# A change to a kernel

A Trainium2 kernel in Tile for eight cores. Each change is traced through the code before it is run; then its result is given, and at the end why.

## The inputs

From the reference program:

~~~python
kernel_name = 'mk_seq_preln_d1_jaxref_r8_727b3c'
_drawn_inputs = setup_float32
def setup_float32(seed: int=0):
    np.random.seed(seed)
    _w = jnp.asarray
    def _L0_attn_setup():
        import jax, jax.numpy as jnp
        import numpy as np
        EMBED_DIM = 128
        NUM_HEADS = 16
        HEAD_DIM = EMBED_DIM // NUM_HEADS
        FEATURE_EPS = 1e-06
        DEN_EPS = 1e-06
        key = jax.random.key(0)
        k_x, k_qw, k_qb, k_ow, k_ob = jax.random.split(key, 5)
        b, l = (2, 256)
        x = jax.random.normal(k_x, (b, l, EMBED_DIM), dtype=jnp.float32)
        s = 1.0 / np.sqrt(EMBED_DIM)
        qkv_w = jax.random.uniform(k_qw, (3 * EMBED_DIM, EMBED_DIM), minval=-s, maxval=s, dtype=jnp.float32)
        qkv_b = jax.random.uniform(k_qb, (3 * EMBED_DIM,), minval=-s, maxval=s, dtype=jnp.float32)
        out_w = jax.random.uniform(k_ow, (EMBED_DIM, EMBED_DIM), minval=-s, maxval=s, dtype=jnp.float32)
        out_b = jax.random.uniform(k_ob, (EMBED_DIM,), minval=-s, maxval=s, dtype=jnp.float32)
        return {'x': x, 'qkv_w': qkv_w, 'qkv_b': qkv_b, 'out_w': out_w, 'out_b': out_b}
    _L0_attn_in = _L0_attn_setup()
    def _L0_ffn_setup():
        import jax, jax.numpy as jnp
        import numpy as np
        B, S, D, E, K = (4, 256, 128, 8, 2)
        H = 4 * D
        key = jax.random.key(0)
        k0, k1, k2, k3 = jax.random.split(key, 4)
        x = jax.random.normal(k0, (B, S, D), dtype=jnp.float32)
        router_w = jax.random.normal(k1, (E, D), dtype=jnp.float32) * 0.02
        w1 = jax.random.normal(k2, (E, H, D), dtype=jnp.float32) * 0.02
        w2 = jax.random.normal(k3, (E, D, H), dtype=jnp.float32) * 0.02
        return {'x': x, 'router_w': router_w, 'w1': w1, 'w2': w2}
    _L0_ffn_in = _L0_ffn_setup()
    _d = {'L0_attn_x': _L0_attn_in['x'], 'L0_attn_qkv_w': _L0_attn_in['qkv_w'], 'L0_attn_qkv_b': _L0_attn_in['qkv_b'], 'L0_attn_out_w': _L0_attn_in['out_w'], 'L0_attn_out_b': _L0_attn_in['out_b'], 'L0_ffn_router_w': _L0_ffn_in['router_w'], 'L0_ffn_w1': _L0_ffn_in['w1'], 'L0_ffn_w2': _L0_ffn_in['w2']}
    _x0 = _d['L0_attn_x']
    _d['L0_attn_x'] = jax.random.normal(jax.random.fold_in(jax.random.key(0), 1), (4, 512, 128), dtype=_x0.dtype)
    del _x0
    return _d
def setup_float32(seed=0):
    import zlib
    import numpy as np
    out = dict(_drawn_inputs(seed))
    spreads = {}
    factors = {'L0_ffn_router_w': 5.241, 'L0_ffn_w1': 4.622, 'L0_ffn_w2': 4.574}
    for name, (base, spread) in spreads.items():
        noise = np.random.default_rng([zlib.crc32(name.encode()), seed]).standard_normal(out[name].shape)
        drawn = base * np.exp(spread * noise) if base else spread * noise
        out[name] = jnp.asarray(drawn.astype(out[name].dtype))
    for name, factor in factors.items():
        out[name] = (out[name] * factor).astype(out[name].dtype)
    return out
def setup_inputs():
    return {k: jnp.asarray(v).astype(jnp.bfloat16) for k, v in setup_float32(0).items()}
~~~

## The kernel

This version passes the check below.

~~~python
import numpy as np
import ml_dtypes
from concourse import mybir, bass
from concourse.libnrt import (
    PhysicalAddress,
    get_dma_mask_from_physical,
    logical_to_physical_core_id,
    TRN2_NUM_CORES_PER_NODE as NODE,
)
from concourse.kernels.custom_comms.operand import DstId, remote_transfer
BF = mybir.dt.bfloat16
F32 = mybir.dt.float32
ALU = mybir.AluOpType
ACTF = mybir.ActivationFunctionType
GROUPS = [list(range(8))]
def input_shard_spec():
    return {
        "L0_attn_x": (("core_a", "core_b"), None, None),
        "L0_ffn_w1": (("core_a", "core_b", "hbm"), None, None),
        "L0_ffn_w2": (("core_a", "core_b", "hbm"), None, None),
    }
def _consts():
    p = np.arange(128)
    ident = np.eye(128, dtype=np.float32)
    neg = np.where(p[:, None] > p[None, :], -1e30, 0.0)
    keep = np.where(p[:, None] > p[None, :], 0.0, 1.0)
    blk = ((p // 8)[:, None, None] == np.arange(16)[None, :, None]).astype(np.float32)
    blk = np.repeat(blk, 9, axis=2).reshape(128, 144)
    both = np.concatenate([np.zeros_like(blk), blk], axis=1)
    c = np.concatenate([ident, neg, keep, both], axis=1)
    return c.astype(ml_dtypes.bfloat16)
def kernel(tc, ins, outs):
    nc = tc.nc
    x, qkv_w, qkv_b = ins["L0_attn_x"], ins["L0_attn_qkv_w"], ins["L0_attn_qkv_b"]
    out_w, out_b = ins["L0_attn_out_w"], ins["L0_attn_out_b"]
    rw, w1, w2 = ins["L0_ffn_router_w"], ins["L0_ffn_w1"], ins["L0_ffn_w2"]
    out = outs[0]
    ctab = nc.inline_tensor(_consts(), name="ctab")
    par_v = nc.vector.snap(nc.vector.partition_id() % 2)
    par_p = nc.gpsimd.snap(nc.gpsimd.partition_id() % 2)
    with (
        tc.sbuf_pool(name="sb", bufs=1) as sb,
        tc.sbuf_pool(name="rot", bufs=2) as rot,
        tc.sbuf_pool(name="hid", bufs=3) as hid,
        tc.psum_pool(name="ps", bufs=1) as psm,
        tc.manual_schedule(),
    ):
        def T(name, shape, dt=BF):
            return sb.tile(shape, dt, name=name)
        count = iter(range(1000))
        def P(bank, shape, dt=F32):
            return psm.tile(shape, dt, name=f"p{next(count)}", offset=int(2048 * bank))
        x_sb = T("x_sb", [128, 4, 128])
        cst = T("cst", [128, 672])
        w1n = T("w1n", [128, 4, 128])
        wqn = T("wqn", [128, 3, 128])
        won = T("won", [128, 128])
        w2n = T("w2n", [128, 512])
        bias = T("bias", [128, 512])
        rwn = T("rwn", [8, 128])
        biasq = T("biasq", [128, 544])
        wqm = T("wqm", [128, 544])
        epsk = T("epsk", [128, 128])
        ones = T("ones", [128, 512])
        half = T("half", [128, 4], F32)
        nc.gpsimd.memset(bias[:], 0.0)
        nc.gpsimd.memset(bias[32:33, 0:256], 1e-6)
        nc.gpsimd.memset(biasq[:], 0.0)
        nc.vector.memset(ones[:], 1.0)
        nc.vector.memset(half[:], -0.5)
        nc.vector.memset(wqm[:], 0.0)
        nc.vector.memset(epsk[:], 1e-6)
        nc.sync.dma_start(out=x_sb[:], in_=x[0].rearrange("(t p) d -> p t d", p=128))
        nc.scalar.dma_start(out=cst[:], in_=ctab[:, :])
        nc.sync.dma_start(out=bias[0:1, 0:384], in_=qkv_b[:].unsqueeze(0))
        nc.scalar.dma_start(out=wqn[:], in_=qkv_w.rearrange("(p s) e -> p s e", s=3))
        nc.sync.dma_start(out=w1n[:], in_=w1[0].rearrange("(p c) d -> p c d", c=4))
        nc.sync.dma_start(out=w2n[:], in_=w2[0])
        nc.sync.dma_start(out=won[:], in_=out_w[:, :])
        nc.sync.dma_start(out=bias[0:1, 384:512], in_=out_b[:].unsqueeze(0))
        nc.sync.dma_start(out=rwn[:], in_=rw[:, :])
        gath = [nc.dram_tensor(f"gath{t}", [1024, 128], BF) for t in range(2)]
        ident = cst[:, 0:128]
        neg = cst[:, 128:256]
        keep = cst[:, 256:384]
        blkpair = cst[:, 384:672]
        blk = cst[:, 528:672]
        warm = T("warm", [128, 1], F32)
        identf = T("identf", [8, 8], F32)
        vx = [T(f"vx{i}", [128, n, 16, 9]) for i, n in enumerate((1, 1, 2))]
        nc.scalar.activation(warm[:], half[:, 0:1], ACTF.Gelu)
        for v in vx:
            nc.gpsimd.memset(v[:, :, :, 8:9], 1.0)
        w1t_me = T("w1t_me", [128, 4, 128])
        w2o = T("w2o", [128, 4, 128])
        w1t = T("w1t", [128, 8, 512])
        w2t = T("w2t", [128, 8, 512])
        wqt = T("wqt", [128, 384])
        rsum = T("rsum", [8, 1], F32)
        rwc = T("rwc", [8, 128], F32)
        rwt = T("rwt", [128, 8], F32)
        x_own = T("x_own", [128, 2, 128])
        st = T("st", [128, 4, 6], F32)
        mv = T("mv", [128, 4, 2], F32)
        ve = [T(f"ve{i}", [128, n], F32) for i, n in enumerate((1, 1, 2))]
        rstd = [T(f"rstd{i}", [128, n], F32) for i, n in enumerate((1, 1, 2))]
        keepe = T("keepe", [128, 128])
        ks = [T(f"ks{t}", [128, 16, 4], F32) for t in range(2)]
        kv1 = [T(f"kv1{t}", [128, 16, 9]) for t in range(2)]
        xn = [T(f"xn{i}", [128, n, 128]) for i, n in enumerate((1, 1, 2))]
        xnt = [T(f"xnt{i}", [128, n, 128]) for i, n in enumerate((1, 1, 3))]
        wot = xnt[2][:, 2, :]
        qk = [T(f"qk{t}", [128, 3, 128]) for t in range(2)]
        qr = [T(f"qr{t}", [128, 4, 128]) for t in range(2)]
        kpre = T("kpre", [128, 2, 128])
        kvm = T("kvm", [128, 2, 144])
        xn2t = T("xn2t", [128, 2, 128])
        res = [T(f"res{t}", [128, 128]) for t in range(2)]
        sc = [T(f"sc{t}", [128, 4, 4, 128]) for t in range(2)]
        def big(slot):
            return P(2 * slot, [128, 2, 4, 128])
        def fill(p, n, width=512):
            for _ in range(n):
                nc.tensor.matmul(p[:, 0].rearrange("p h q -> p (h q)")[:, 0:width], ones[:, 0:128], ones[:, 0:width],
                                 start=True, stop=True)
        def src(s):
            if s < 2:
                return x_sb[:, bass.ds(par_v * 2 + s, 1), :].rearrange("p o d -> p (o d)")
            return x_sb[:, s - 2, :]
        def bn(s):
            nc.vector.bn_stats(st[:, s, :], src(s))
        def aggr(s):
            nc.vector.bn_aggr(mv[:, s, :], st[:, s, :])
        def vee(i):
            lo, n = (0, 1, 2)[i], (1, 1, 2)[i]
            nc.vector.tensor_scalar(ve[i][:], mv[:, lo:lo + n, 1], 1e-5, None, op0=ALU.add)
            nc.gpsimd.tensor_tensor(rstd[i][:], ve[i][:], half[:, 0:n], ALU.pow)
        def norm(s):
            i, j = (s, 0) if s < 2 else (2, s - 2)
            nc.vector.tensor_scalar(xn[i][:, j, :], src(s), mv[:, s, 0:1], rstd[i][:, j:j + 1],
                                    op0=ALU.subtract, op1=ALU.mult)
        def xtrans(i):
            n = 1 if i < 2 else 2
            pt = P((5, 5, 4)[i], [128, n + (i == 2), 128], BF)
            for j in range(n):
                nc.tensor.transpose(pt[:, j, :], xn[i][:, j, :], ident)
            if i == 2:
                nc.tensor.transpose(pt[:, 2, :], won[:], ident)
            return pt
        pqk, pqr = {}, {}
        def headplanes(ap):
            return ap.rearrange("e (a x) -> e a x", a=4)[:, :, 0:128].rearrange("e a (g r) -> e a g r", g=4)[:, :, :, 0:8]
        def byhead(ap):
            return ap.rearrange("e (g a r) -> e a g r", g=4, a=4)
        def mm(out, l, r, start, stop):
            nc.tensor.matmul(out, l, r, start=start, stop=stop, skip_group_check=True)
        def bias_qk(t, n):
            mm(pqk[t][:, 0, :], bias[:, 0:128], ones[:, 0:128], True, False)
            mm(pqk[t][:, 1, :], bias[:, 128:256], ones[:, 0:128], False, False)
            mm(pqk[t][:, 2:2 + n, :], ones[:, 0:128],
               bias[:, 128:128 + 128 * n].rearrange("p (s f) -> p s f", s=n), False, False)
        def bias_qr(t):
            for a in range(4):
                mm(pqr[t][:, a, :], biasq[:, a * 128:a * 128 + 128], ones[:, 0:128], a == 0, False)
        def proj_qk(t, n):
            xt = xnt[t][:, 0, :]
            mm(pqk[t][:, 0, :], wqt[:, 0:128], xt, False, False)
            mm(pqk[t][:, 1, :], wqt[:, 128:256], xt, False, False)
            mm(pqk[t][:, 2:2 + n, :], xt, wqt[:, 128:128 + 128 * n].rearrange("p (s f) -> p s f", s=n), False, True)
        def proj_qr(t):
            for a in range(4):
                mm(pqr[t][:, a, :], wqm[:, a * 128:a * 128 + 128], xnt[t][:, 0, :], False, a == 3)
        def proj_v(t, p):
            mm(p[:, 0, :], ones[:, 0:128], bias[:, 256:384], True, False)
            mm(p[:, 0, :], xnt[t][:, 0, :], wqt[:, 256:384], False, True)
        def bias_pre():
            pqk["p"] = P(4, [128, 2, 2, 128])
            for j in range(2):
                mm(pqk["p"][:, j], ones[:, 0:128], bias[:, 128:384].rearrange("p (s f) -> p s f", s=2), j == 0, False)
        def proj_pre():
            for j in range(2):
                mm(pqk["p"][:, j], xnt[2][:, j, :], wqt[:, 128:384].rearrange("p (s f) -> p s f", s=2), False, j == 1)
        def qkevac(t):
            nc.vector.tensor_scalar(qk[t][:], pqk[t][:, 0:3], 1e-6, None, op0=ALU.max)
        def vevac(i, p):
            nc.scalar.activation(vx[i][:, :, :, 0:8], p.rearrange("p s (h e) -> p s h e", h=16), ACTF.Copy)
        def vslot(t):
            return vx[t][:, 0].rearrange("p h e -> p (h e)")
        def qrevac(t):
            nc.scalar.activation(qr[t][:], pqr[t][:], ACTF.Relu)
        def mask(p):
            for g2 in range(2):
                nc.tensor.matmul(p[:, g2], ident, neg.unsqueeze(1).broadcast_to([128, 4, 128]),
                                 start=True, stop=False)
        def sc_main(t, half_, p, first):
            for g2 in range(2):
                r = slice(32 * (half_ * 2 + g2), 32 * (half_ * 2 + g2) + 32)
                nc.tensor.matmul(p[:, g2], qk[t][r, 1, :], qr[t][r, :, :], start=first, stop=True)
        def eps_rows(t):
            k = qk[t][:, 2, :].rearrange("p (h e) -> p h e", h=16)
            for n in (4, 2, 1):
                a = ks[t][:, :, 0:n]
                nc.gpsimd.tensor_tensor(a, k[:, :, 0:n], k[:, :, n:2 * n], ALU.add)
                k = a
            nc.gpsimd.tensor_tensor(kv1[t][:], vx[t][:, 0], ks[t][:, :, 0:1].broadcast_to([128, 16, 9]), ALU.mult)
        def sc_act(t, half_, p):
            nc.scalar.activation(sc[t][:, half_ * 2:half_ * 2 + 2].rearrange("p g h q -> p (g h q)"),
                                 p[:].rearrange("p g h q -> p (g h q)"), ACTF.Relu)
        def sc_dve(t, half_, p):
            nc.vector.tensor_tensor(sc[t][:, half_ * 2:half_ * 2 + 2].rearrange("p g h q -> p (g h) q"),
                                    p[:].rearrange("p g h q -> p (g h) q"),
                                    keep.unsqueeze(1).broadcast_to([128, 8, 128]), ALU.mult)
        def state(z):
            ps = P((4, 4)[z], [128, 144])
            if z == 0:
                for s in range(2):
                    v = vx[2][:, s].rearrange("p h e -> p (h e)")
                    nc.tensor.matmul(ps[:], epsk[:], v, start=(s == 0), stop=False)
                    nc.tensor.matmul(ps[:], kpre[:, s, :], v, start=False, stop=(s == 1))
            else:
                nc.tensor.matmul(ps[:], qk[0][:, 2, :], vslot(0), start=True, stop=True)
            m = blk if z else blkpair[:, bass.ds(par_v * 144, 144)]
            nc.vector.tensor_tensor(kvm[:, z, :], ps[:], m, ALU.mult)
        pav = [None, None]
        def av(t, lo=0, hi=16):
            first = pav[t] is None
            if first:
                pav[t] = P((6, 4)[t], [128, 16, 9])
            for h in range(lo, hi):
                nc.tensor.matmul(pav[t][:, h, :], sc[t][:, h // 4, h % 4, :], vx[t][:, 0, h, :],
                                 start=(first and h == lo), stop=False, skip_group_check=True)
        def av_state(t):
            paf = pav[t][:].rearrange("p h e -> p (h e)")
            nc.tensor.matmul(paf, keepe[:], kv1[t][:].rearrange("p h e -> p (h e)"), start=False, stop=False,
                             skip_group_check=True)
            for z in range(t + 1):
                nc.tensor.matmul(paf, qk[t][:, 0, :], kvm[:, z, :], start=False, stop=(z == t),
                                 skip_group_check=True)
        at = [None, None]
        att = [None, None]
        rec = [None, None]
        def quot_a(t):
            rec[t] = rot.tile([128, 16], F32, name="rec")
            nc.vector.reciprocal(rec[t][:], pav[t][:, :, 8])
        def quot_b(t):
            at[t] = rot.tile([128, 16, 8], BF, name="at")
            nc.vector.scalar_tensor_tensor(at[t][:], rec[t][:].unsqueeze(2).broadcast_to([128, 16, 8]), 1e6,
                                           pav[t][:, :, 0:8], op0=ALU.min, op1=ALU.mult)
        px = [None, None]
        pxt = [None, None]
        def attrans(t):
            pt = P((5, 5)[t], [128, 128], BF)
            nc.tensor.transpose(pt[:], at[t][:].rearrange("p h e -> p (h e)"), ident)
            att[t] = rot.tile([128, 128], BF, name="att")
            nc.vector.tensor_copy(out=att[t][:], in_=pt[:])
        def resid(t):
            px[t] = P((7, 4)[t], [128, 128])
            nc.tensor.matmul(px[t][:], ident, x_own[:, t, :], start=True, stop=False)
            nc.tensor.matmul(px[t][:], ones[:, 0:128], bias[:, 384:512], start=False, stop=False)
        def oproj(t):
            nc.tensor.matmul(px[t][:], att[t][:], wot, start=False, stop=True)
        accs = [None, None]
        rs2 = [None, None]
        mv2 = [None, None]
        x2s = [None, None]
        def ln2a(t):
            st2 = rot.tile([128, 6], F32, name="st2")
            mv2[t] = rot.tile([128, 2], F32, name="mv2")
            ve2 = rot.tile([128, 1], F32, name="ve2")
            rs2[t] = rot.tile([128, 1], F32, name="rs2")
            nc.vector.bn_stats(st2[:], px[t][:])
            nc.vector.bn_aggr(mv2[t][:], st2[:])
            nc.vector.tensor_scalar(ve2[:], mv2[t][:, 1:2], 1e-5, None, op0=ALU.add)
            nc.gpsimd.tensor_tensor(rs2[t][:], ve2[:], half[:, 0:1], ALU.pow)
        def ln2b(t):
            x2 = rot.tile([128, 128], BF, name="x2")
            nc.vector.tensor_scalar(x2[:], px[t][:], mv2[t][:, 0:1], rs2[t][:], op0=ALU.subtract, op1=ALU.mult)
            x2s[t] = x2
        def ln2c(t):
            pt = P((5, 5)[t], [128, 128], BF)
            nc.tensor.transpose(pt[:], x2s[t][:], ident)
            nc.vector.tensor_copy(out=xn2t[:, t, :], in_=pt[:])
        def acc_init(t):
            accs[t] = rot.tile([128, 128], F32, name="acc")
            nc.scalar.activation(accs[t][:], px[t][:], ACTF.Copy)
        x1t = [None, None]
        def x1tr(t):
            p = P((6, 5)[t], [128, 128])
            nc.tensor.matmul(p[:], x_own[:, t, :], ident, start=True, stop=False)
            nc.tensor.matmul(p[:], bias[:, 384:512], ones[:, 0:128], start=False, stop=False)
            nc.tensor.matmul(p[:], wot, att[t][:], start=False, stop=True)
            x1t[t] = rot.tile([128, 128], F32, name="x1t")
            nc.scalar.activation(x1t[t][:], p[:], ACTF.Copy)
        us = [None, None]
        def logits(t):
            us[t] = P((6, 5)[t], [128, 8])
            nc.tensor.matmul(us[t][:], x1t[t][:], rwt[:], start=True, stop=True)
        gates = [None, None]
        gt = [{}, {}]
        def gate_a(t):
            u = us[t]
            for n in ("m8", "d8", "th", "e8", "ge", "g8"):
                gt[t][n] = rot.tile([128, 8], F32, name=n)
            gt[t]["es"] = rot.tile([128, 1], F32, name="es")
            m8, d8, th, ge = (gt[t][n] for n in ("m8", "d8", "th", "ge"))
            nc.vector.max(m8[:], u[:])
            nc.vector.tensor_scalar(d8[:], u[:], m8[:, 0:1], 0.5, op0=ALU.subtract, op1=ALU.mult)
            nc.vector.tensor_scalar(ge[:], u[:], m8[:, 1:2], None, op0=ALU.is_ge)
        def gate_act(t):
            nc.scalar.activation(gt[t]["th"][:], gt[t]["d8"][:], ACTF.Tanh, scale=rs2[t][:])
        def gate_b(t):
            th, e8, ge, g8, es = (gt[t][n] for n in ("th", "e8", "ge", "g8", "es"))
            nc.vector.tensor_scalar(th[:], th[:], -0.5, 0.5, op0=ALU.mult, op1=ALU.add)
            yield
            nc.vector.reciprocal(th[:], th[:])
            yield
            nc.vector.tensor_scalar(e8[:], th[:], -1.0, None, op0=ALU.add, op1=ALU.add, accum_out=es[:])
            yield
            nc.vector.reciprocal(es[:], es[:])
            yield
            nc.vector.scalar_tensor_tensor(g8[:], e8[:], es[:], ge[:], op0=ALU.mult, op1=ALU.mult)
            gates[t] = g8
            yield
        hs = {}
        def up(i):
            t, ep = divmod(i, 4)
            ph = phs.pop(i, None) or big(i % 2)
            for e2 in range(2):
                for c in range(4):
                    nc.tensor.matmul(ph[:, e2, c, :], w1t[:, ep * 2 + e2, c * 128:(c + 1) * 128], xn2t[:, t, :],
                                     start=True, stop=True)
            if i < 7:
                h = hid.tile([128, 2, 4, 128], BF, name="hT")
                nc.scalar.activation(h[:], ph[:], ACTF.Gelu)
                hs[i] = (h[:, 0], h[:, 1])
            else:
                two = [sb.tile([128, 4, 128], BF, name=f"hL{e2}") for e2 in range(2)]
                for e2 in range(2):
                    nc.scalar.activation(two[e2][:], ph[:, e2], ACTF.Gelu)
                hs[i] = (two[0][:], two[1][:])
        phs = {}
        ybs = [rot.tile([128, 128], F32, name="yb") for _ in range(2)]
        def down(i):
            t, ep = divmod(i, 4)
            x1, yb = accs[t], ybs[t]
            for e2 in range(2):
                e = ep * 2 + e2
                if e == 6:
                    nc.vector.tensor_tensor(x1[:], x1[:], yb[:], ALU.add)
                py = P(6 + e % 2 if t == 0 else 4 + e % 4, [128, 128])
                for c in range(4):
                    nc.tensor.matmul(py[:], hs[i][e2][:, c, :], w2t[:, e, c * 128:(c + 1) * 128],
                                     start=(c == 0), stop=(c == 3))
                g = gates[t][:, e:e + 1]
                if e == 1:
                    nc.vector.tensor_scalar(yb[:], py[:], g, None, op0=ALU.mult)
                else:
                    a = yb if e2 and e < 6 else x1
                    nc.vector.scalar_tensor_tensor(res[t][:] if e == 7 else a[:], py[:], g, a[:],
                                                   op0=ALU.mult, op1=ALU.add)
        with tc.collective(replica_groups=GROUPS, shared_outs=[w1t[:], w2t[:]], sems=2) as cc:
            dm = big(0)
            fill(dm, 5)
            pqr[0], pqk[0] = P(2, [128, 4, 128]), P(3, [128, 3, 128])
            bn(0)
            bn(2)
            aggr(0)
            vee(0)
            bn(3)
            aggr(2)
            aggr(3)
            vee(2)
            nc.scalar.activation(headplanes(biasq[0:1, :]), byhead(bias[0:1, 0:128]), ACTF.Copy)
            bias_qk(0, 1)
            pwq = P(4, [128, 3, 128], BF)
            for s in range(3):
                nc.tensor.transpose(pwq[:, s, :], wqn[:, s, :], ident)
            nc.scalar.activation(wqt[:].rearrange("e (p s) -> e s p", s=3), pwq[:], ACTF.Copy)
            pw1 = P(0, [128, 4, 128], BF)
            for c in range(4):
                nc.tensor.transpose(pw1[:, c, :], w1n[:, c, :], ident)
            norm(0)
            bn(1)
            pt0 = xtrans(0)
            bias_qr(0)
            nc.scalar.activation(w1t_me[:], pw1[:], ACTF.Copy)
            aggr(1)
            nc.vector.tensor_copy(out=headplanes(wqm[:]), in_=byhead(wqt[:, 0:128]))
            nc.vector.tensor_copy(out=xnt[0][:], in_=pt0[:])
            vee(1)
            norm(2)
            norm(3)
            nc.gpsimd.tensor_copy(out=identf[:], in_=cst[0:8, 0:8])
            cc.remote_dma_broadcast_einops(
                w1t[:], w1t_me[:].rearrange("p c f -> p (c f)"), remote_sem=cc.sems[0], repeat="R p f -> S p R f")
            nc.gpsimd.tensor_scalar(keepe[:], keep, 1e-6, None, op0=ALU.mult)
            proj_qr(0)
            proj_qk(0, 1)
            qrevac(0)
            qkevac(0)
            pv0 = P(6, [128, 1, 128])
            proj_v(0, pv0)
            vevac(0, pv0[:])
            nc.scalar.activation(rwc[:], rwn[:], ACTF.Copy, scale=-1.0 / 128, accum_out=rsum[:])
            pt2 = xtrans(2)
            pA0 = big(0)
            mask(pA0)
            norm(1)
            nc.vector.tensor_copy(out=xnt[2][:], in_=pt2[:])
            eps_rows(0)
            nc.gpsimd.tensor_copy(out=x_own[:], in_=x_sb[:, bass.ds(par_p * 2, 2), :])
            sc_main(0, 0, pA0, False)
            sc_act(0, 0, pA0)
            pt1 = xtrans(1)
            nc.vector.tensor_copy(out=xnt[1][:], in_=pt1[:])
            pw2 = P(7, [128, 4, 128], BF)
            for c in range(4):
                nc.tensor.transpose(pw2[:, c, :], w2n[:].rearrange("d (p c) -> d c p", c=4)[:, c, :], ident)
            nc.vector.tensor_copy(out=w2o[:], in_=pw2[:])
            cc.remote_dma_broadcast_einops(
                w2t[:], w2o[:].rearrange("p c f -> p (c f)"), remote_sem=cc.sems[1], repeat="R p f -> S p R f")
            pB0 = big(1)
            sc_main(0, 1, pB0, True)
            sc_dve(0, 1, pB0)
            bias_pre()
            proj_pre()
            nc.scalar.activation(kpre[:], pqk["p"][:, :, 0], ACTF.Relu)
            vevac(2, pqk["p"][:, :, 1])
            pqk[1] = P(5, [128, 4, 128])
            bias_qk(1, 2)
            proj_qk(1, 2)
            pqr[1] = P(7, [128, 4, 128])
            bias_qr(1)
            proj_qr(1)
            qrevac(1)
            av(0, 0, 8)
            qkevac(1)
            state(0)
            av(0, 8, 16)
            pA1, pB1 = big(0), big(1)
            mask(pA1)
            av_state(0)
            vevac(1, pqk[1][:, 3:4])
            nc.scalar.activation(rwc[:], rwn[:], ACTF.Identity, bias=rsum[:])
            sc_main(1, 0, pA1, False)
            sc_act(1, 0, pA1)
            quot_a(0)
            quot_b(0)
            state(1)
            mask(pB1)
            eps_rows(1)
            attrans(0)
            resid(0)
            sc_main(1, 1, pB1, False)
            nc.sync.dma_start(out=gath[0][0:256, :].rearrange("(p f) d -> p (f d)", p=128),
                              in_=x_own[:].rearrange("p t d -> p (t d)"))
            nc.sync.dma_start(out=gath[0][256:512, :].rearrange("(p f) d -> p (f d)", p=128),
                              in_=x_sb[:, 0:2].rearrange("p t d -> p (t d)"))
            for t, z in ((0, 1), (1, 0), (1, 1)):
                nc.sync.dma_start(out=gath[t][z * 512:(z + 1) * 512, :].rearrange("(p f) d -> p (f d)", p=128),
                                  in_=x_sb[:].rearrange("p t d -> p (t d)"))
            cc.wait_inc(cc.sems[0], 16, acquire=[w1t[:]])
            oproj(0)
            x1tr(0)
            ln2a(0)
            sc_act(1, 1, pB1)
            prw = P(5, [128, 8])
            nc.tensor.transpose(prw[:], rwc[:], identf[:])
            nc.vector.tensor_copy(out=rwt[:], in_=prw[:])
            fl = P(5, [128, 1, 4, 128])
            fill(fl, 2)
            logits(0)
            cc.wait_inc(cc.sems[1], 16, acquire=[w2t[:]])
            ln2b(0)
            ln2c(0)
            av(1)
            av_state(1)
            gate_a(0)
            gate_act(0)
            acc_init(0)
            quot_a(1)
            up(0)
            quot_b(1)
            attrans(1)
            up(1)
            resid(1)
            oproj(1)
            x1tr(1)
            ln2a(1)
            gb = gate_b(0)
            next(gb)
            next(gb)
            next(gb)
            next(gb)
            ln2b(1)
            next(gb)
            up(2)
            ln2c(1)
            down(0)
            up(3)
            logits(1)
            gate_a(1)
            gate_act(1)
            acc_init(1)
            down(1)
            for _ in gate_b(1):
                pass
            up(4)
            down(2)
            up(5)
            down(3)
        def gather(cg, t):
            recv = cg.sems[t]
            for arm in tc.SwitchCoreId([mybir.EngineType.Pool], n=NODE):
                me = arm.logical % 8
                dst = logical_to_physical_core_id(arm.logical - me, arm.node_id_4, trn_type="TRN2")
                ok = get_dma_mask_from_physical(arm.pa.phys, dst)
                eng = [e for e in range(16) if ok >> e & 1][-8:]
                pa = PhysicalAddress.from_phys(dst)
                cg.remote_dma_fused([remote_transfer(
                    dst_ids=[DstId(rid=pa.rid, pnc=pa.pnc)], dma_engine_mask=sum(1 << e for e in eng),
                    remote_sem=recv.sem, src=res[t][:], dst=gath[t][me * 128:(me + 1) * 128, :])])
                if me == 0:
                    cg.wait_inc(recv, 64, acquire=[gath[t][:, :]])
            nc.sync.dma_start(
                out=out.rearrange("b l d -> (b l) d").rearrange("(r t p) d -> t r (p d)", r=8, t=2)[t],
                in_=gath[t][:, :].rearrange("(r p) d -> r (p d)", r=8))
        with tc.collective(replica_groups=GROUPS, shared_outs=[gath[0][:, :], gath[1][:, :]], sems=2) as cg:
            gather(cg, 0)
            up(6)
            down(4)
            up(7)
            down(5)
            down(6)
            down(7)
            gather(cg, 1)
~~~

## The check

Each version is built for the chip and then run in the instruction-level simulator with its race detector on. The run must end, and the outputs must be finite and agree with the reference within bounds. A version can fail by a data race, a semaphore race, a deadlock, NaN or inf, wrong values, a read of memory that it has not written, or a refusal by the build. The simulator fills memory that was never written with NaN and refuses most reads of bytes that still belong to an earlier tile. Tile gives a tile its slot at its first write; tiles of one tag take their slots in the order in which the code first writes them, while other ready work may be reordered; a deadlock over slots is found when the kernel is built.

## Change 1, to the kernel above

~~~diff
--- before.py
+++ after.py
@@ -293,7 +293,7 @@
             nc.scalar.activation(x1t[t][:], p[:], ACTF.Copy)
         us = [None, None]
         def logits(t):
-            us[t] = P((6, 5)[t], [128, 8])
+            us[t] = P((6, 7)[t], [128, 8])
             nc.tensor.matmul(us[t][:], x1t[t][:], rwt[:], start=True, stop=True)
         gates = [None, None]
         gt = [{}, {}]
@@ -347,7 +347,7 @@
                 e = ep * 2 + e2
                 if e == 6:
                     nc.vector.tensor_tensor(x1[:], x1[:], yb[:], ALU.add)
-                py = P(6 + e % 2 if t == 0 else 4 + e % 4, [128, 128])
+                py = P(6 + e % 2 if i < 2 else 4 + e % 4, [128, 128])
                 for c in range(4):
                     nc.tensor.matmul(py[:], hs[i][e2][:, c, :], w2t[:, e, c * 128:(c + 1) * 128],
                                      start=(c == 0), stop=(c == 3))
@@ -426,32 +426,30 @@
             proj_pre()
             nc.scalar.activation(kpre[:], pqk["p"][:, :, 0], ACTF.Relu)
             vevac(2, pqk["p"][:, :, 1])
+            av(0, 0, 8)
             pqk[1] = P(5, [128, 4, 128])
             bias_qk(1, 2)
             proj_qk(1, 2)
+            qkevac(1)
             pqr[1] = P(7, [128, 4, 128])
             bias_qr(1)
+            state(0)
             proj_qr(1)
             qrevac(1)
-            av(0, 0, 8)
-            qkevac(1)
-            state(0)
             av(0, 8, 16)
-            pA1, pB1 = big(0), big(1)
-            mask(pA1)
             av_state(0)
             vevac(1, pqk[1][:, 3:4])
             nc.scalar.activation(rwc[:], rwn[:], ACTF.Identity, bias=rsum[:])
+            pA1, pB1 = big(0), big(1)
+            mask(pA1)
             sc_main(1, 0, pA1, False)
             sc_act(1, 0, pA1)
             quot_a(0)
             quot_b(0)
-            state(1)
-            mask(pB1)
             eps_rows(1)
             attrans(0)
             resid(0)
-            sc_main(1, 1, pB1, False)
+            state(1)
             nc.sync.dma_start(out=gath[0][0:256, :].rearrange("(p f) d -> p (f d)", p=128),
                               in_=x_own[:].rearrange("p t d -> p (t d)"))
             nc.sync.dma_start(out=gath[0][256:512, :].rearrange("(p f) d -> p (f d)", p=128),
@@ -463,6 +461,8 @@
             oproj(0)
             x1tr(0)
             ln2a(0)
+            mask(pB1)
+            sc_main(1, 1, pB1, False)
             sc_act(1, 1, pB1)
             prw = P(5, [128, 8])
             nc.tensor.transpose(prw[:], rwc[:], identf[:])
@@ -479,34 +479,38 @@
             gate_act(0)
             acc_init(0)
             quot_a(1)
+            quot_b(1)
+            gb = gate_b(0)
+            next(gb)
             up(0)
-            quot_b(1)
             attrans(1)
+            next(gb)
+            next(gb)
+            next(gb)
             up(1)
+            next(gb)
             resid(1)
             oproj(1)
             x1tr(1)
             ln2a(1)
-            gb = gate_b(0)
-            next(gb)
-            next(gb)
-            next(gb)
-            next(gb)
+            up(2)
             ln2b(1)
-            next(gb)
-            up(2)
-            ln2c(1)
+            acc_init(1)
             down(0)
             up(3)
+            ln2c(1)
+            down(1)
+            gb = gate_b(1)
+            up(4)
             logits(1)
             gate_a(1)
             gate_act(1)
-            acc_init(1)
-            down(1)
-            for _ in gate_b(1):
-                pass
-            up(4)
+            next(gb)
+            next(gb)
             down(2)
+            next(gb)
+            next(gb)
+            next(gb)
             up(5)
             down(3)
         def gather(cg, t):
~~~

### Trace

1. Hunks, in order.
 - `logits`: `us[1]` goes from bank 5 to bank 7.
 - `down`: the bank rule becomes `6 + e % 2 if i < 2 else 4 + e % 4`, so down(2) uses banks 4 and 5 and down(3) uses 6 and 7.
 - Attention hunk: `av(0, 0, 8)`, `qkevac(1)` and `state(0)` move up. `pA1, pB1` and `mask(pA1)` move down, and so does `state(1)`.
 - `mask(pB1)` and `sc_main(1, 1, pB1, False)` move behind `ln2a(0)`.
 - Tail hunk: `quot_b(1)` and the steps of `gb` move up. `acc_init(1)`, `ln2c(1)`, `logits(1)` and the gate of t=1 are reordered around up and down. Tags touched outside PSUM: `hT` (3 slots) and the two-slot `rot` tags.

2. Bank 6: does `av(0, 0, 8)` meet an unfinished `pv0`? `vevac(0, pv0[:])` reads `pv0` far earlier, so bank 6 is free. Heads 0..7 read `sc[0]` groups 0 and 1, written by `sc_act(0, 0, pA0)`. Heads 8..15 come after `sc_dve(0, 1, pB0)`. Only h=0 of the first call has start true. The second call finds `pav[0]` set, so the bank's bits are not cleared a second time.

3. Banks 4, 5 and 7 in the middle.
 - `pqk["p"]` (bank 4) is last read by `vevac(2, pqk["p"][:, :, 1])`, before `state(0)` claims bank 4. `kpre` and `vx[2]` are written by then.
 - `qkevac(1)` follows `proj_qk(1, 2)`, whose last matmul completes plane 3. Planes 0..2 are complete too, as PSUM writes land in issue order.
 - `state(0)` now sits between `bias_qr(1)` and `proj_qr(1)`. Does its start disturb the open `pqr[1]` sums? The Trainium skill's PSUM page limits the cleared region to the bank that is written: 4 against 7. The sums survive.
 - `vevac(1, pqk[1][:, 3:4])` still precedes `attrans(0)`, the next user of bank 5. `qrevac(1)` precedes `resid(0)` on bank 7.

4. `state(1)` after `resid(0)`: its bank 4 was last read by the multiply of `state(0)` into `kvm[:, 0]`. It writes `kvm[:, 1]`, needed only by `av_state(1)`, later. `px[0]` stays open in bank 7 meanwhile, a different bank.

5. Banks 0..3: `pA1` is first written after `sc_act(0, 0, pA0)`, and `pB1` after `sc_dve(0, 1, pB0)`. Could anything take banks 2 and 3 between the call `big(1)` and `mask(pB1)`? No tile between uses them. `mask(pB1)` directly before `sc_main(1, 1, ...)` puts a 128-row matmul and then a 32-row one into one bank. The skill's measured collision is between different row tiles of one tiling mode; here g2=0 and g2=1 go to separate banks, so no two 32-row tiles share one. `sc_act(1, 1, pB1)` follows, ahead of `av(1)`.

6. Bank 6 again: `x1tr(0)` follows `quot_b(0)`, the last reader of `pav[0]`. `us[0]` follows the copy into `x1t[0]`.

7. Gate of t=0: nexts are 1, then 3, then 1, five in all. The fifth runs the `g8` instruction and sets `gates[0]`, before `down(0)`. The first reads `th` after `gate_act(0)`.

8. Tail, banks 4 and 5: `quot_b(1)` ends `pav[1]`; `resid(1)` then takes bank 4. `x1tr(1)` takes bank 5 after the `att[1]` copy. `px[1]` is read by `ln2a(1)`, `ln2b(1)` and `acc_init(1)`, all before `down(2)` writes bank 4 with e=4. `ln2c(1)` uses bank 5 and copies to `xn2t[:, 1]` before `up(4)` reads it and before e=5 writes bank 5.

9. Tail, banks 6 and 7: down(0) and down(1) use them after `gate_a(0)` (the last reader of `us[0]`) and `acc_init(0)` (the last of `px[0]`). Does `us[1]` in bank 7 collide with e=3? That result is consumed within `down(1)`, before `logits(1)`. `gate_a(1)` reads `us[1]` three times; `gate_b` touches only SBUF. down(3) takes bank 7 with e=7 later. down(4) restarts at bank 4, after e=4 was consumed.

10. `hT` with 3 slots: up 0, 1, 2, then down 0, up 3, down 1, up 4, down 2, up 5, down 3, up 6. Each fourth write follows the down that frees its slot; `up(7)` uses `hL`. No slot cycle.

11. Gate of t=1: `gb = gate_b(1)` runs nothing until `next`, so `gt[1]` is filled by `gate_a(1)` first. Two nexts plus three reach `gates[1]` before `down(4)`. `rs2[1]` comes from `ln2a(1)`. Each `rot` tag here has two tiles in two slots.

12. Collectives: broadcasts, `cc.wait_inc` lines and gathers keep their order. `up(0)` and `down(0)` still follow their waits.

13. Nothing found. The riskiest new access is `us[1]` in bank 7 between e=3 and e=7; `gate_a(1)` ahead of `down(3)`, and the multiply-add inside `down(1)`, close it. The forecast is a pass.

Verdict before the run: it passes the check (chance of passing: 91 in 100).

### Result

The version passed the check.

## Why change 1 passed

A near version deadlocked:

~~~text
concourse.bass_interp.DeadlockException: Deadlock detected!
Tile p38_533 (needed by I-534, InstMatmult from kernel.py::281) is waiting for a slot of tag 'offset=10240 bytes=2048 bufs=1 align_bytes=32' of pool 'ps' (bufs=1); all of that tag's slots are held by p37_531.
If the tiles on a line above must be live at the same time, raise bufs= for their tag or give some of them another tag.
If tiles on the same bytes must be live at the same time, give one of them other bytes, for example with offset= or a larger ring window.
Core 0, ins I-535, InstTensorCopy from kernel.py::282 deadlocked waiting for instruction I-534, InstMatmult from kernel.py::281 to complete in instruction I-535
[cut]
~~~

From that version to this one:

~~~diff
--- before.py
+++ after.py
@@ -294,5 +294,5 @@
         us = [None, None]
         def logits(t):
-            us[t] = P((6, 5)[t], [128, 8])
+            us[t] = P((6, 7)[t], [128, 8])
             nc.tensor.matmul(us[t][:], x1t[t][:], rwt[:], start=True, stop=True)
         gates = [None, None]
@@ -499,11 +499,11 @@
             down(0)
             up(3)
-            logits(1)
             ln2c(1)
-            gate_a(1)
-            gate_act(1)
             down(1)
             gb = gate_b(1)
             up(4)
+            logits(1)
+            gate_a(1)
+            gate_act(1)
             next(gb)
             next(gb)
~~~

The place closest to breaking is PSUM bank 5 around `ln2c(1)`. The `ps` pool has `bufs=1`, so the next tile at an offset waits until the one before it has had its last use. The message's `offset=10240` is 5 × 2048, bank 5.

In the near version `logits(1)` put `us[1]` in bank 5. `ln2c(1)` followed, whose transpose wants bank 5, and only then came `gate_a(1)`, which holds the reads of `us[1]`. The transpose therefore waited for a slot whose release stood behind it in the code's order. `P` numbers its tiles from 0 in call order. Counted through the near version, `p37` is `us[1]` and `p38` is the `pt` of `ln2c(1)`, whose transpose and copy are the `InstMatmult` and the waiting `InstTensorCopy` that the message names. That copy stands ahead of the reads in `gate_a(1)` on the same engine, so the reads that would free the slot wait behind it.

This version removes the cycle twice. `us[t] = P((6, 7)[t], [128, 8])` moves the tile to bank 7, and `logits(1)` now stands after `ln2c(1)` with `gate_a(1)` directly behind it. By the printed order either edit alone would break this cycle (not run). In bank 7, e=3 is consumed inside `down(1)` before `us[1]` is written, and `gate_a(1)` reads it before e=7 of `down(3)`.

The rule is the slot wait stated in the message.

The trace in hindsight. The forecast was right. Step 9 decided it: it bounds `us[1]` in bank 7 by e=3 before and e=7 after, with all three reads in `gate_a(1)`. Step 8 covers `ln2c(1)` in bank 5, though no step asks what `us[1]` in bank 5 would have met there. The recounts hold: five `yield`s met by 1+3+1 and 2+3 nexts, banks 4 to 7 for e=4 to 7, and three `hT` slots each freed before the fourth write. The pass settles the slot order, which is checked when the kernel is built. It does not settle step 5's doubt about a 128-row and then a 32-row matmul in one bank on the chip (not run).

To carry over. When a change reorders calls that share a one-slot PSUM bank, list for each bank the tiles in code order and check that the last reader of each tile stands before the first write of the next one.
